# A change to a kernel

A Trainium2 kernel in raw Bass. Each change is traced through the code before it is run; then its result is given, and at the end why.

## The inputs

From the reference program:

~~~python
kernel_name = 'mk_conv_preact_d2_conv_nchw128_r2_3a5c0e'
~~~

The reference program's inputs, by name, type and shape:

~~~text
x: float32 [8, 64, 80, 80]
L0_conv_w_off: float32 [18, 64, 3, 3]
L0_conv_b_off: float32 [18]
L0_conv_w_conv: float32 [64, 64, 3, 3]
L0_conv_b_conv: float32 [64]
L1_conv_gamma: float32 [64]
L1_conv_beta: float32 [64]
L1_conv_w1: float32 [128, 64]
L1_conv_b1: float32 [128]
L1_conv_w2: float32 [64, 128]
L1_conv_b2: float32 [64]
~~~

## The kernel

This version passes the check below. Parts that the changes do not touch are left out, as marked.

~~~python
import itertools
from contextlib import ExitStack
import numpy as np
import concourse.bass as bass
from concourse import mybir
F32 = mybir.dt.float32
BF16 = mybir.dt.bfloat16
F16 = mybir.dt.float16
I32 = mybir.dt.int32
ALU = mybir.AluOpType
ACT = mybir.ActivationFunctionType
AX = mybir.AxisListType
N_IMG, C, H, W = 8, 64, 80, 80
PAIRS = N_IMG // 2
# ... lines 15 to 18 left out
HID = 2 * C
# ... lines 20 to 23 left out
LAST = PAIRS * BANDS
# ... lines 25 to 27 left out
ROWS = 4
CPX = ROWS * W
# ... lines 30 to 38 left out
AHEAD = 64
# ... lines 40 to 100 left out
        self.n += 1
        self.eng.wait_ge(self.sem, self.n)
A_LEAD, D_LAG = 12, 14
# ... lines 104 to 115 stand in the diff
ZFULL = 3000
SPREAD_SLOT = -4
LATE_STEPS = (-13, -12, -11, -10, -9)
# ... lines 119 to 122 left out
def table_bands(s):
# ... lines 124 to 126 left out
    return (i,) if 0 <= i < LAST else ()
def offset_bands(s):
# ... lines 129 to 131 left out
    return (i,) if i < LAST else ()
def pair_at(steps, s, step=0):
    return next((q for q, slots in enumerate(steps) if slots[step] == s), None)
def sums_bands(s):
    return (s - D_LAG,) if D_LAG <= s < D_LAG + LAST else ()
def difference_bands(s):
    i = s + 1 - D_LAG
    if s < LAST - 1:
        return (i,) if i >= 0 else ()
    return tuple(k for k in ((i, i + 1) if s == LAST - 1 else (i + 1,)) if k < LAST)
def ffn_bands(s):
    if s < LAST:
        return sums_bands(s)
    return (FFN_SLOT[s],) if s in FFN_SLOT else ()
def inside_all(i):
    return i if 0 <= i < LAST else None
def program(nc, x_d, x_rows_d, w_off_d, b_off_d, w_conv_d, b_conv_d, gamma_d, beta_d, w1_d, b1_d, w2_d, b2_d, const_d, tables, sums, kmap_d, list_i_d, list_f_d, out_d):
    with ExitStack() as ctx:
# ... lines 150 to 165 left out
        w2_lhs = sb("w2_lhs", [HID, C])
# ... lines 167 to 177 left out
        hid = sb("hid", [P, 2, 2, CPX])
# ... lines 179 to 194 left out
        at = 0
# ... lines 196 to 208 left out
        svs = sb("svs", [P, 2, 28])
# ... lines 210 to 297 left out
        def chunk_of(buf, b, k):
            return buf[:, X0 + (2 * b + k) * CPX:X0 + (2 * b + k + 1) * CPX]
        ps = ctx.enter_context(nc.psum_tensor("ps", [P, 8, 512], F32))
        flat = ps[:, :, :].rearrange("p b n -> p (b n)")
        TURN, CONV, TWO, FFN, SMALL = 0, 2, 4, 6, 7
# ... lines 303 to 307 left out
        grp_in = sem("grp_in"); grp_out = sem("grp_out"); grp_in_a = sem("grp_in_a"); grp_out_a = sem("grp_out_a")
        ln_in = sem("ln_in"); ln_out = sem("ln_out"); ln_in_a = sem("ln_in_a"); ln_out_a = sem("ln_out_a")
# ... lines 310 to 331 left out
        y_ok = sem("y_ok")
        y_tail = [sem(f"y_tail{k}") for k in range(2)]
# ... lines 334 to 339 stand in the diff
        def pair_rows(q, u):
            return BANDS // 2 * (q + 1)
        @block.sync
        def _(sp):
# ... lines 344 to 415 left out
            def store_y(i):
                q, b = divmod(i, BANDS)
                u = i % 2
                sp.wait_ge(y_ok, AHEAD + 2 * i + 2)
                sp.dma_start(out_d[:, q * PX + b * BPX:q * PX + (b + 1) * BPX], y_of(i)).then_inc(y_stored(i)[0], 16)
            def load_maps(q):
                for u in range(2):
                    sp.wait_ge(m_out[u], AHEAD + 16 * 3 * pair_rows(q, u))
                if q == 2:
                    sp.wait_ge(wtok_ok, AHEAD + LAST)
                if q == 3:
                    sp.wait_ge(off_ps, AHEAD + LAST)
# ... lines 428 to 446 left out
            def store_special(q):
                sp.wait_ge(r_done, AHEAD + q + 1)
                for u in range(2):
                    sp.wait_ge(y_out[u], AHEAD + 16 * pair_rows(q, u))
                for slot in range(SLOTS):
                    at = sp.value_load(lst[0:1, slot:slot + 1], min_val=0, max_val=PAIRS * PX - SEG)
                    sp.dma_start(out_d[:, bass.ds(at, SEG)], y_sp[:, slot * SEG:(slot + 1) * SEG]).then_inc(y_fix, 16)
            def all_lists():
                sp.wait_ge(wtok_ok, AHEAD + LAST)
# ... lines 456 to 468 left out
            def map_steps(s):
                q = pair_at(MAPS_STEPS, s)
                if q is not None:
                    load_maps(q)
                q = pair_at(MAPS_STEPS, s, 3)
                if q is not None:
                    store_counts(q)
                q = pair_at(MAPS_STEPS, s, 5)
# ... lines 477 to 480 left out
            for s in range(FIRST_SLOT, LAST):
# ... lines 482 to 502 left out
                for m in sums_bands(s):
                    store_sums(m)
                    store_y(m)
# ... lines 506 to 513 stand in the diff
                        store_sums(i)
                map_steps(s)
# ... lines 516 to 523 stand in the diff
            for counter in (d_ok, z_ps, t_ps, wtok_ok, z_sb, z_high, tok_ok, w_sb, w_ps, x1_ok, m_ps, m_sb, feat_ok, h_sb, f_ps, y_ok, e_ok,
                            r_done, conv_ps, off_ps, *tok_out, *m_out, *z_shift, *y_out, *y_tail):
                pool.sem_inc(counter, AHEAD)
# ... lines 527 to 562 left out
            for n in range(LAST):
# ... lines 564 to 580 left out
        def _(act):
# ... lines 582 to 648 left out
            def features(i):
                q, b = divmod(i, BANDS)
                u, sv = i % 2, svs[:, q % 2]
                src = band_of(xb[q], b)
                act.wait_ge(norm_b, q + 1)
                act.wait_ge(x1_ok, AHEAD + i + 1)
                act.wait_ge(m_ps, AHEAD + 2 * (i - 1 if i > TAIL else i))
                s_out, q_out = features_of(i)
                nc.scalar.activation(s_out, src, ACT.Sign, bias=sv[:, 8:9], scale=sv[:, 7:8])
                nc.scalar.activation(q_out, src, ACT.Square, bias=sv[:, 8:9], scale=sv[:, 7:8])
                act.wait_ge(d_ok, AHEAD + i + 1)
                nc.scalar.activation(difference_of(i), difference_of(i), ACT.Abs, scale=sv[:, 7:8]).then_inc(feat_ok, 1)
            def pixel_sums(i, k):
# ... lines 662 to 664 left out
                nc.scalar.activation(m_band[:, k * CPX:(k + 1) * CPX], ps[0:96, SMALL, 0:CPX], ACT.Copy).then_inc(m_sb, 1)
            def tail_sums(i):
                bank = CONV
                act.wait_ge(m_ps, AHEAD + 2 * i + 2)
                if i == TAIL + 1:
                    for u in range(2):
                        act.wait_ge(tok_out[u], AHEAD + 16 * 4 * ((LAST - BANDS) // 2))
                else:
                    act.wait_ge(m_out[i % 2], AHEAD + 16 * 3 * (i // 2))
                nc.scalar.activation(sums_of(i).rearrange("p (k n) -> p k n", k=2), ps[0:96, bank:bank + 2, 0:CPX], ACT.Copy).then_inc(m_sb, 2)
            def relu(i, k):
                q = i // BANDS
                act.wait_ge(bias_ok, q + 1)
                act.wait_ge(h_ps, 2 * i + k + 1)
                act.wait_ge(f_ps, AHEAD + 2 * i + k - 1)
                for im in range(2):
                    ins = nc.scalar.activation(hid[:, k, im, :], ps[:, hidden_bank(i, k) + im, 0:CPX], ACT.Relu, bias=b1_gain[:, q % 2, im:im + 1])
                ins.then_inc(h_sb, 1)
            def own_term(i):
                q, b = divmod(i, BANDS)
                u, sv = i % 2, svs[:, q % 2]
                act.wait_ge(norm_b, q + 1)
                act.wait_ge(x1_ok, AHEAD + i + 1)
                stored, count = y_stored(i)
                act.wait_ge(stored, AHEAD + 16 * count)
                if in_tail(i):
                    act.wait_ge(conv_ps, AHEAD + 2 * LAST)
                nc.scalar.activation(y_of(i), band_of(xb[q], b), ACT.Identity,
                                     bias=sv[:, 24:25], scale=sv[:, 23:24]).then_inc(e_ok, 1)
# ... lines 694 to 707 left out
            def norm_seeds(batch):
                act.wait_ge(r_dve, batch * 6 + 3)
                nc.scalar.activation(rn[:, 1], rn[:, 0], ACT.Ln, scale=LN_SHIFT).then_inc(ln_r, 1)
                act.wait_ge(ln_r, batch + 1)
                nc.scalar.activation(rn[:, 2], rn[:, 1], ACT.Exp, scale=-0.5).then_inc(r_act, 1)
            def exponents(batch):
                act.wait_ge(r_dve, batch * 6 + 4)
                nc.scalar.activation(sel[:, 0], sim[:, :, :], ACT.Exp).then_inc(r_act, 1)
            def relu_special(batch):
                act.wait_ge(r_pe, batch * 4 + 3)
                for im in range(2):
                    ins = nc.scalar.activation(hid_sp[:, im, :], ps[:, TURN + im, 0:P], ACT.Relu, bias=b1)
                ins.then_inc(r_act, 1)
# ... lines 721 to 726 left out
            def all_special():
# ... lines 728 to 733 left out
                with act.Fori(0, rounds) as i:
# ... lines 735 to 745 left out
                    norm_seeds(batch)
                    exponents(batch)
                    relu_special(batch)
# ... lines 749 to 752 left out
            def seed(q, k):
                sv = svs[:, q % 2]
                a, b = ((4, 6), (11, 12))[k]
                rsqrt_seed(sv[:, a:a + 1], sv[:, 5:6], sv[:, b:b + 1], ln_in, ln_out, 2 * q + k + 1)
            def special_squares(s):
                q = pair_at(SPECIAL_STEPS, s)
                if q is not None:
                    act.wait_ge(list_out, 16 * 2 * (q + 2))
                    squares(q)
            rsqrt_seed(sa[:, 4:5], sa[:, 5:6], sa[:, 6:7], ln_in_a, ln_out_a, 1)
            for s in range(FIRST_SLOT, LAST):
                n, a, a1 = inside_all(s), table_bands(s), table_bands(s + 1)
                norm, norm_in = pair_at(NORM_STEPS, s), NORM_IN_SLOT.get(s)
                for m in sums_bands(s):
                    relu(m, 0)
                    pixel_sums(m, 0)
                special_squares(s)
                if pair_at(SPECIAL_STEPS, s, 1) is not None:
                    norm_seeds(pair_at(SPECIAL_STEPS, s, 1))
                if n is not None:
# ... lines 773 to 780 stand in the diff
                for i in a:
                    if i >= BANDS:
# ... lines 783 to 790 left out
                for m in sums_bands(s):
                    pixel_sums(m, 1)
                if norm is not None:
                    seed(norm, 0)
                for i in a:
                    partial_sums(i)
                if norm_in is not None:
# ... lines 798 to 805 stand in the diff
                    features(i)
                for i in ffn_bands(s + 1):
                    own_term(i)
# ... lines 809 to 812 left out
                    shifts_times_sums(s + 1)
                if pair_at(MAPS_STEPS, s, 5) is not None:
# ... lines 815 to 822 stand in the diff
                        pixel_sums(TAIL, k)
                else:
                    for i in sums_bands(s - 1):
                        if i > TAIL:
# ... lines 827 to 846 stand in the diff
            all_special()
        @block.vector
        def _(v):
# ... lines 850 to 863 left out
            def variance(t, bank, taken, given, count):
                v.wait_ge(taken, count)
                link(nc.vector.tensor_copy(t[:, 2:4], ps[:, bank, 0:2]))
# ... lines 867 to 870 left out
            def refine(t, val, seed, dst, taken, count):
                v.wait_ge(taken, count)
                link(nc.vector.tensor_tensor(t[:, 9:10], seed, seed, ALU.mult))
                link(nc.vector.tensor_tensor(t[:, 9:10], t[:, 9:10], val, ALU.mult))
                link(nc.vector.tensor_scalar(t[:, 9:10], t[:, 9:10], -0.5, 1.5, ALU.mult, ALU.add))
                link(nc.vector.tensor_tensor(dst, t[:, 9:10], seed, ALU.mult))
# ... lines 877 to 910 left out
            def late_setup(step):
# ... lines 912 to 931 left out
                if step == 4:
                    link(nc.vector.tensor_tensor(conv_lhs[:, 1].rearrange("p t c -> p (t c)"), turned[:, 0:TAPS * C],
                                                 conv_lhs[:, 0].rearrange("p t c -> p (t c)"), ALU.subtract))
                    nc.vector.tensor_copy(w2_lhs[:, :], turned[:, TAPS * C + P:]).then_inc(ready, 1)
# ... lines 936 to 1021 left out
            def norm_begin(q):
# ... lines 1023 to 1025 left out
                nc.vector.tensor_copy(sv[:, 18:20], sv[:, 0:2]).then_inc(grp_in, 1)
            def norm_scale(q):
                sv = svs[:, q % 2]
# ... lines 1029 to 1033 left out
                nc.vector.tensor_scalar(sv[:, 11:12], sv[:, 11:12], EPS, None, ALU.add).then_inc(ln_in, 1)
            def norm_gain(q):
                sv = svs[:, q % 2]
# ... lines 1037 to 1047 left out
            def norm_bias(q):
                v.wait_ge(gain_ps, q + 1)
                nc.vector.tensor_scalar(b1_gain[:, q % 2, :], ps[:, FFN:FFN + 2, 0], b1, None, ALU.add).then_inc(bias_ok, 1)
            def difference(i):
# ... lines 1052 to 1059 left out
                v.wait_ge(m_ps, AHEAD + 2 * (n - 3 if n >= TAIL + 2 else n - 1))
# ... lines 1061 to 1066 left out
                                               in1=band_of(xb[q], b), op0=ALU.mult, op1=ALU.add).then_inc(d_ok, 1)
            def output(i, k):
                u = i % 2
# ... lines 1070 to 1076 stand in the diff
                link(nc.vector.tensor_reduce(mm[:, 0:2], df, AX.X, ALU.max))
                link(nc.vector.tensor_reduce(mm[:, 4:6], df, AX.X, ALU.min))
                nc.vector.tensor_scalar(mm[:, 2:4], mm[:, 4:6], -1.0, None, ALU.mult).then_inc(sm_dve, 1)
# ... lines 1080 to 1147 left out
            def listed(q):
# ... lines 1149 to 1151 left out
                st_f, st_i, bank = list_f[q], list_i[q], map_bank(q)
# ... lines 1153 to 1184 left out
            def norms(batch, link):
# ... lines 1186 to 1189 left out
            def similarities(batch, link):
                v.wait_ge(r_act, batch * 5 + 3)
                link(nc.vector.tensor_scalar(rn[:, 2], rn[:, 2], LN_SHIFT ** 0.5, None, ALU.mult))
                for _ in range(2):
                    link(nc.vector.tensor_tensor(rn[:, 3], rn[:, 2], rn[:, 2], ALU.mult))
                    link(nc.vector.tensor_tensor(rn[:, 3], rn[:, 3], rn[:, 0], ALU.mult))
                    link(nc.vector.tensor_scalar(rn[:, 3], rn[:, 3], -0.5, 1.5, ALU.mult, ALU.add))
                    link(nc.vector.tensor_tensor(rn[:, 2], rn[:, 2], rn[:, 3], ALU.mult))
                link(nc.vector.tensor_tensor(rn[:, 4], rn[:, 5], rn[:, 2], ALU.mult))
                nc.vector.tensor_tensor(sim[:].rearrange("p i j -> p j i"), rn[:, 4],
                                        rn[:, 2, GEN // 2, :].unsqueeze(1).broadcast_to([P, GEN, 2]), ALU.mult).then_inc(r_dve, 1)
                v.wait_ge(r_dve, batch * 6 + 4)
            def ranks(batch, link):
                s_i = sim[:].unsqueeze(2).broadcast_to([P, 2, GEN, GEN])
                s_j = sim[:].unsqueeze(3).broadcast_to([P, 2, GEN, GEN])
                link(nc.vector.tensor_tensor(cmp[:, 0], s_i, s_j, ALU.is_gt))
                link(nc.vector.tensor_tensor(cmp[:, 1], s_i, s_j, ALU.is_equal))
                low = const("lower")
                for im in range(2):
                    link(nc.vector.tensor_tensor(cmp[:, 1, im].rearrange("p a b -> p (a b)"),
                                                 cmp[:, 1, im].rearrange("p a b -> p (a b)"), low, ALU.mult))
                link(nc.vector.tensor_tensor(cmp[:, 0], cmp[:, 0], cmp[:, 1], ALU.add))
                link(nc.vector.tensor_reduce(sel[:, 1], cmp[:, 0], AX.X, ALU.add))
                v.wait_ge(counts_in, (batch + 1) * (16 * SLOTS))
                link(nc.vector.tensor_tensor(sel[:, 2], sel[:, 1],
                                             counts_b[:, :].unsqueeze(2).broadcast_to([P, 2, GEN]), ALU.is_lt))
            def weights(batch, link):
# ... lines 1217 to 1224 left out
            def aggregate(batch, link):
# ... lines 1226 to 1236 left out
            def special_output(batch):
                v.wait_ge(r_pe, batch * 4 + 4)
                v.wait_ge(lst_ok, 1)
                nc.vector.tensor_tensor(y_sp[:, :], ps[:, SMALL, 0:P], x_sp[:], ALU.add).then_inc(r_done, 1)
            def all_special():
                v.wait_ge(y_fix, 16 * SLOTS * (PAIRS - 1))
                rounds = v.value_load(runs[0:1, 0:1], min_val=1, max_val=NSEG // SLOTS * PAIRS)
                with v.Fori(0, rounds) as i:
# ... lines 1245 to 1254 left out
                    norms(batch, rlink)
                    similarities(batch, rlink)
                    ranks(batch, rlink)
                    weights(batch, rlink)
                    aggregate(batch, rlink)
                    special_output(batch)
# ... lines 1261 to 1272 left out
            def at_begin(s):
                for step, work in ((2, counts), (4, ranked), (5, listed)):
                    if pair_at(MAPS_STEPS, s, step) is not None:
                        work(pair_at(MAPS_STEPS, s, step))
# ... lines 1277 to 1287 stand in the diff
                        work(pair_at(MAPS_STEPS, s, step))
            def at_end(s):
                for step, work in ((0, extremes), (2, marks)):
                    if pair_at(MAPS_STEPS, s, step) is not None:
                        work(pair_at(MAPS_STEPS, s, step))
            for s in range(FIRST_SLOT, LAST):
                n, a, r = inside_all(s), table_bands(s), inside_all(s - 2)
                norm, norm_in = pair_at(NORM_STEPS, s), NORM_IN_SLOT.get(s)
# ... lines 1296 to 1300 left out
                at_begin(s)
# ... lines 1302 to 1309 left out
                if n is not None:
                    link(add_columns(n))
# ... lines 1312 to 1319 stand in the diff
                    variance(sa, SMALL, grp_out_a, ln_in_a, norm_in + 1)
                if pair_at(NORM_STEPS, s, 1) is not None:
                    norm_bias(pair_at(NORM_STEPS, s, 1))
                in_middle(s)
# ... lines 1324 to 1327 left out
                for m in ffn_bands(s):
                    output(m, 0)
                for i in difference_bands(s):
                    both_differences(i)
                if norm is not None:
                    norm_scale(norm)
# ... lines 1334 to 1338 left out
                for m in ffn_bands(s):
                    output(m, 1)
                if r is not None:
# ... lines 1342 to 1349 stand in the diff
                for i in offset_bands(s - 1):
                    if i % 5 == 4 and i >= BANDS:
# ... lines 1352 to 1358 left out
            for s in range(LAST, END_SLOT):
                f, norm = ffn_bands(s - 1) if s > LAST else (), pair_at(NORM_STEPS, s)
# ... lines 1361 to 1389 stand in the diff
        def _(pe):
            pe.wait_ge(c_in, 16)
            ident = const("ident")
            read = {TURN: None, CONV: None, TWO: None, FFN: None, SMALL: None}
            def take(bank):
                if read[bank]:
                    pe.wait_ge(*read[bank])
            def late_setup():
                pe.wait_ge(ready, 2)
                take(TURN)
# ... lines 1400 to 1403 left out
                read[TURN] = (ready, 3)
            def group_mean(t, taken, given, count, seen, seen_count):
                pe.wait_ge(taken, count)
                take(SMALL)
                nc.tensor.matmul(ps[:, SMALL, 0:2], const("group"), t[:, 18:20], start=True, stop=True).then_inc(given, 1)
                read[SMALL] = (seen, seen_count)
            def gain_bias(q):
                sv = svs[:, q % 2]
                pe.wait_ge(norm_b, q + 1)
                take(FFN)
                take(SMALL)
                for im in range(2):
                    a = slice(im * C, (im + 1) * C)
                    ins = nc.tensor.matmul(ps[:, FFN + im, 0:1], w1_dup[a, :], sv[a, 16:17], start=True, stop=True)
                ins.then_inc(gain_ps, 1)
                read[FFN] = read[SMALL] = (bias_ok, q + 1)
            def partial_sums(i):
                bank = sums_bank(i)
                pe.wait_ge(g_ok, i + 1)
                take(bank)
                for k in range(2):
                    ins = nc.tensor.matmul(ps[:, bank + k, 0:CPX], off_lhs[:, :], normal_of(i)[:, k * CPX:(k + 1) * CPX],
                                           start=True, stop=True)
                ins.then_inc(z_ps, 1)
                read[bank] = (z_sb, AHEAD + i + 1)
            def tokens(i):
                pe.wait_ge(g_ok, i + 1)
                take(TURN)
# ... lines 1432 to 1435 left out
            def offsets(i):
# ... lines 1437 to 1453 left out
                read[FFN] = (pos_ok, i + 1)
            def turn_back(n):
                pe.wait_ge(wtok_ok, AHEAD + n + 1)
                take(TURN)
                for im in range(2):
                    for t in range(TILES):
                        k = im * TILES + t
                        ins = nc.tensor.transpose(flat[:, TURN * 512 + k * C:TURN * 512 + (k + 1) * C].bitcast(F16),
                                                  wsplit[:, t, im].rearrange("p a c -> p (a c)"), ident_h[:, :])
                ins.then_inc(w_ps, 1)
                read[TURN] = (w_sb, AHEAD + n + 1)
# ... lines 1465 to 1484 left out
            def hidden(i, k):
                q, b = divmod(i, BANDS)
                TWO = hidden_bank(i, k)
                pe.wait_ge(gain_ok, q + 1)
                pe.wait_ge(x1_ok, AHEAD + i + 1)
                take(TWO)
                for im in range(2):
                    a = slice(im * C, (im + 1) * C)
                    ins = nc.tensor.matmul(ps[:, TWO + im, 0:CPX], w1_gain[a, q % 2, :], chunk_of(xb[q], b, k)[a, :], start=True, stop=True)
# ... lines 1494 to 1505 stand in the diff
                take(SMALL)
                part = slice(k * CPX, (k + 1) * CPX)
                nc.tensor.matmul(ps[0:32, SMALL, 0:CPX], const("blk"), difference_of(i)[:, part], start=True, stop=True)
                for j in range(2):
                    nc.tensor.matmul(ps[32:64, SMALL, 0:CPX], hash_lhs[:, j, :], s_band[:, part], start=(j == 0), stop=(j == 1))
                nc.tensor.matmul(ps[64:96, SMALL, 0:CPX], blk_bf[:, :], q_band[:, part], start=True, stop=True).then_inc(m_ps, 1)
                read[SMALL] = (m_sb, AHEAD + 2 * i + k + 1)
            def tail_sums(i):
                bank = CONV
                s_in, q_in = features_of(i)
                pe.wait_ge(feat_ok, AHEAD + i + 1)
                take(bank)
                for k in range(2):
                    part = slice(k * CPX, (k + 1) * CPX)
                    nc.tensor.matmul(ps[0:32, bank + k, 0:CPX], const("blk"), difference_of(i)[:, part], start=True, stop=True)
                    for j in range(2):
                        nc.tensor.matmul(ps[32:64, bank + k, 0:CPX], hash_lhs[:, j, :], s_in[:, part], start=(j == 0), stop=(j == 1))
                    nc.tensor.matmul(ps[64:96, bank + k, 0:CPX], blk_bf[:, :], q_in[:, part], start=True, stop=True).then_inc(m_ps, 1)
                read[bank] = (m_sb, AHEAD + 2 * i + 2)
            def small_step(q, step):
                SMALL = map_bank(q)
                pe.wait_ge(sm_dve, 5 * q + step)
                take(SMALL)
                if step == 1:
                    nc.tensor.transpose(ps[0:4, SMALL, 0:H], mm[:, 0:4], const("ident", H)[:, 0:H]).then_inc(sm_pe, 1)
                    read[SMALL] = (sm_dve, 5 * q + 2)
                elif step == 2:
                    nc.tensor.matmul(ps[0:H, SMALL, 0:4], const("one", 4).broadcast_to([4, H]), diag[:, 0:4], start=True, stop=True).then_inc(sm_pe, 1)
                    read[SMALL] = (kmap_ok, q + 1)
                elif step == 3:
                    nc.tensor.matmul(ps[0:H, SMALL, 0:SPR], const("ident", H)[:, 0:H], seg[:, 0], start=True, stop=False)
                    nc.tensor.matmul(ps[0:H, SMALL, 0:SPR], const("pair", H), seg[:, 1], start=False, stop=True).then_inc(sm_pe, 1)
                    read[SMALL] = (sm_dve, 5 * q + 4)
                elif step == 4:
# ... lines 1540 to 1542 left out
                    read[SMALL] = (sm_dve, 5 * q + 5)
                elif step == 5:
# ... lines 1545 to 1553 left out
                    read[SMALL] = (lst_ok, q + 1)
# ... lines 1555 to 1564 left out
            def spread_weights(batch):
                pe.wait_ge(r_dve, batch * 6 + 5)
                pe.wait_ge(lst_ok, 1)
                for j in range(GEN):
                    ins = nc.tensor.matmul(ps[:, (TURN, TURN + 1, SMALL)[j // 3], (j % 3) * P:(j % 3 + 1) * P],
                                           wrep[:, j].rearrange("p i c -> p (i c)"), ident, start=True, stop=True)
                ins.then_inc(r_pe, 1)
            def hidden_special(batch):
                pe.wait_ge(r_dve, batch * 6 + 6)
                pe.wait_ge(lst_ok, 1)
                for im in range(2):
                    a = slice(im * C, (im + 1) * C)
                    ins = nc.tensor.matmul(ps[:, TURN + im, 0:P], w1_dup[a, :], agg0[a, :], start=True, stop=True)
                ins.then_inc(r_pe, 1)
            def second_special(batch):
                pe.wait_ge(r_act, batch * 5 + 5)
                pe.wait_ge(lst_ok, 1)
                for im in range(2):
                    ins = nc.tensor.matmul(ps[im * C:(im + 1) * C, SMALL, 0:P], w2_lhs[:, :], hid_sp[:, im, :], start=True, stop=True)
                ins.then_inc(r_pe, 1)
            def all_special():
                take(TURN)
                take(SMALL)
                pe.wait_ge(lst_ok, PAIRS)
                rounds = pe.value_load(runs[0:1, 0:1], min_val=1, max_val=NSEG // SLOTS * PAIRS)
                with pe.Fori(0, rounds) as i:
                    batch = i + (PAIRS - 1)
                    patch_dots(batch)
                    spread_weights(batch)
# ... lines 1594 to 1603 stand in the diff
                if pair_at(NORM_STEPS, s, 1) is not None:
                    gain_bias(pair_at(NORM_STEPS, s, 1))
# ... lines 1606 to 1612 stand in the diff
                    read[TURN] = (r_act, q * 5 + 5)
            def at_end(s):
                for at, step in ((1, 2), (3, 4), (4, 5)):
                    if pair_at(MAPS_STEPS, s, at) is not None:
                        small_step(pair_at(MAPS_STEPS, s, at), step)
                q = pair_at(SPECIAL_STEPS, s)
                if q is not None:
# ... lines 1620 to 1632 stand in the diff
                    read[SMALL] = (r_done, AHEAD + q + 1)
            def spread_scales():
                pe.wait_ge(spread_ok, 1)
                take(SMALL)
                nc.tensor.matmul(ps[:, SMALL, 0:2 * P], const("one").broadcast_to([P, P]), spread_in, start=True, stop=True).then_inc(spread_ok, 1)
                read[SMALL] = (spread_ok, 3)
            group_mean(sa, grp_in_a, grp_out_a, 1, ln_in_a, 1)
            pe.wait_ge(off_ok, 1)
            for s in range(FIRST_SLOT, LAST):
                n, c1, c0 = inside_all(s), inside_all(s - 2), inside_all(s - 1)
                a = table_bands(s)
                for m in sums_bands(s):
                    hidden(m, 0)
# ... lines 1646 to 1651 stand in the diff
                    second(m, 0)
                if s == -1:
# ... lines 1654 to 1657 left out
                for m in sums_bands(s):
# ... lines 1659 to 1667 left out
                for m in sums_bands(s):
                    second(m, 1)
# ... lines 1670 to 1675 left out
            for s in range(LAST, END_SLOT):
                if s == LAST:
                    convolve(LAST - 2, 1)
                    hidden(TAIL, 0)
                    pixel_sums(TAIL, 0)
                    convolve(LAST - 1, 0)
                    convolve(LAST - 1, 1)
                    read[CONV] = (x1_ok, AHEAD + LAST)
# ... lines 1684 to 1699 stand in the diff
        "L1_conv_w1", "L1_conv_b1", "L1_conv_w2", "L1_conv_b2"]
def first_rows(x):
    rows = np.zeros((2, IMG_ENTRIES, 2, C), np.float32)
    for im in range(2):
# ... lines 1704 to 1732 left out
~~~

## The check

Each version is built for the chip and then run in the instruction-level simulator with its race detector on. The run must end, and the outputs must be finite and agree with the reference within bounds. A version can fail by a data race, a semaphore race, a deadlock, NaN or inf, wrong values, a read of memory that it has not written, or a refusal by the build. The simulator fills memory that was never written with NaN and refuses most reads of bytes that still belong to an earlier tile. The race detector takes semaphore waits and drains, with what follows from them, as order. Queue order serves between TensorE's matmuls and transposes, except in the row-tile case below; on another engine it does not order a compute instruction's write after an earlier compute instruction's read, whatever the distance. It also counts as data races, when nothing orders them, two engines on one PSUM bank and 32-partition quadrant, reads included; two matmuls from different row tiles of one tiling mode into one bank and quadrant; and two Pool instructions in which different Q7 cores both read or both write the same 16 partitions, the cores being counted from each operand's start partition. A wait on an engine's compute instruction covers its earlier compute instructions. Most reads of SBUF or PSUM bytes last written under another tensor's name are refused, padding included.

## Change 1, to the kernel above

~~~diff
--- before.py
+++ after.py
@@ -104,12 +104,12 @@
 NORM_IN_SLOT = {-2: 1, BANDS - 3: 2, 2 * BANDS - 3: 3}
 STATS_SLOT = {-8: (1, 0, 3), -7: (1, 3, 6), -6: (1, 6, 10), -5: (1, 10, 12), -4: (1, 12, 14), -3: (1, 14, 16), 3: (2, 0, 4), 4: (2, 4, 8), 5: (2, 8, 12), 6: (2, 12, 16), 13: (3, 0, 4), 14: (3, 4, 8), 15: (3, 8, 12), 16: (3, 12, 16)}
 LOAD_SLOT = {2: 1, 3: BANDS}
-FIRST_SLOT, END_SLOT = -14, 63
+FIRST_SLOT, END_SLOT = -14, 66
 NORM_STEPS = ((12, 13), (22, 23), (32, 33), (41, 42))
-MAPS_STEPS = ((24, 25, 26, 27, 28, 29), (34, 35, 36, 37, 38, 39), (44, 45, 46, 47, 48, 49), (55, 57, 58, 60, 61, 62))
-SPECIAL_STEPS = ((30, 31, 32, 33, 34), (41, 42, 44, 45, 46), (50, 51, 53, 55, 56))
+MAPS_STEPS = ((24, 25, 26, 27, 28, 29), (34, 35, 36, 37, 38, 39), (44, 45, 46, 47, 48, 49), (55, 57, 58, 60, 63, 64))
+SPECIAL_STEPS = ((30, 31, 31, 32, 33, 33, 34), (41, 42, 42, 44, 45, 45, 46), (50, 51, 52, 54, 55, 56, 63))
 TAIL = 26
-FFN_SLOT = {40: 26, 41: 27, 42: 28, 44: 29, 45: 30, 47: 31, 49: 32, 51: 33, 54: 34, 55: 35, 57: 36, 58: 37, 60: 38, 61: 39}
+FFN_SLOT = {40: 26, 43: 27, 44: 28, 46: 29, 48: 30, 49: 31, 52: 32, 55: 33, 56: 34, 57: 35, 59: 36, 62: 37, 63: 38, 64: 39}
 LIST = 2560
 SHIFTS = [3 + 3 * (b % ZRING == 0 and b > 0) + 3 * (b % ZRING == ZRING - 1) + (b == 0) + (b == BANDS - 1) for b in range(BANDS)]
 WHOLE = 2 * BANDS
@@ -334,6 +334,8 @@
         y_out = [sem(f"y_out{k}") for k in range(2)]
         def hidden_bank(i, k):
             return TURN if i >= TAIL and k else TWO
+        def output_bank(i, k):
+            return TURN if i >= TAIL and k else FFN
         def map_bank(q):
             return CONV if q == PAIRS - 1 else SMALL
         block = ctx.enter_context(nc.Block())
@@ -506,8 +508,8 @@
                 for i in a:
                     if i < WHOLE or i % BANDS > 0:
                         shift_taps(i)
-                if pair_at(SPECIAL_STEPS, s, 4) is not None:
-                    store_special(pair_at(SPECIAL_STEPS, s, 4))
+                if pair_at(SPECIAL_STEPS, s, 6) is not None:
+                    store_special(pair_at(SPECIAL_STEPS, s, 6))
             for s in range(LAST, END_SLOT):
                 if s > LAST:
                     for i in sums_bands(s - 1):
@@ -516,8 +518,8 @@
                 if s > LAST:
                     for i in ffn_bands(s - 1):
                         store_y(i)
-                if pair_at(SPECIAL_STEPS, s, 4) is not None:
-                    store_special(pair_at(SPECIAL_STEPS, s, 4))
+                if pair_at(SPECIAL_STEPS, s, 6) is not None:
+                    store_special(pair_at(SPECIAL_STEPS, s, 6))
             all_lists()
         @block.gpsimd
         def _(pool):
@@ -773,8 +775,8 @@
                     high_part(n)
                 for m in sums_bands(s):
                     relu(m, 1)
-                if pair_at(SPECIAL_STEPS, s, 3) is not None:
-                    relu_special(pair_at(SPECIAL_STEPS, s, 3))
+                if pair_at(SPECIAL_STEPS, s, 4) is not None:
+                    relu_special(pair_at(SPECIAL_STEPS, s, 4))
                 for i in a1:
                     if i < BANDS:
                         normalised(i)
@@ -798,8 +800,8 @@
                     rsqrt_seed(sa[:, 4:5], sa[:, 5:6], sa[:, 6:7], ln_in_a, ln_out_a, norm_in + 1)
                 if n is not None:
                     to_ring(n)
-                if pair_at(SPECIAL_STEPS, s, 1) is not None:
-                    exponents(pair_at(SPECIAL_STEPS, s, 1))
+                if pair_at(SPECIAL_STEPS, s, 2) is not None:
+                    exponents(pair_at(SPECIAL_STEPS, s, 2))
                 if norm is not None:
                     seed(norm, 1)
                 for i in sums_bands(s + 1):
@@ -815,8 +817,6 @@
                     first_patches(pair_at(MAPS_STEPS, s, 5))
             for s in range(LAST, END_SLOT):
                 f, norm = ffn_bands(s), pair_at(NORM_STEPS, s)
-                if pair_at(SPECIAL_STEPS, s, 3) is not None:
-                    relu_special(pair_at(SPECIAL_STEPS, s, 3))
                 if s == LAST:
                     for k in range(2):
                         relu(TAIL, k)
@@ -827,20 +827,22 @@
                             tail_sums(i)
                     if norm is not None:
                         seed(norm, 0)
-                    for m in f:
-                        relu(m, 0)
-                        relu(m, 1)
-                special_squares(s)
-                if pair_at(SPECIAL_STEPS, s, 1) is not None:
-                    norm_seeds(pair_at(SPECIAL_STEPS, s, 1))
-                if norm is not None:
-                    seed(norm, 1)
+                        seed(norm, 1)
                 for i in sums_bands(s + 1):
                     features(i)
                 for i in ffn_bands(s + 1):
                     own_term(i)
+                if s > LAST:
+                    for m in f:
+                        relu(m, 0)
+                        relu(m, 1)
+                if pair_at(SPECIAL_STEPS, s, 4) is not None:
+                    relu_special(pair_at(SPECIAL_STEPS, s, 4))
+                special_squares(s)
                 if pair_at(SPECIAL_STEPS, s, 1) is not None:
-                    exponents(pair_at(SPECIAL_STEPS, s, 1))
+                    norm_seeds(pair_at(SPECIAL_STEPS, s, 1))
+                if pair_at(SPECIAL_STEPS, s, 2) is not None:
+                    exponents(pair_at(SPECIAL_STEPS, s, 2))
                 q = pair_at(MAPS_STEPS, s, 5)
                 if q is not None and q < PAIRS - 1:
                     first_patches(q)
@@ -1070,7 +1072,7 @@
                 v.wait_ge(f_ps, AHEAD + 2 * i + k + 1)
                 v.wait_ge(e_ok, AHEAD + i + 1)
                 y = y_of(i)[:, k * CPX:(k + 1) * CPX]
-                nc.vector.tensor_tensor(y, ps[:, FFN, 0:CPX], y, ALU.add).then_inc(y_ok, 1)
+                nc.vector.tensor_tensor(y, ps[:, output_bank(i, k), 0:CPX], y, ALU.add).then_inc(y_ok, 1)
             def extremes(q):
                 v.wait_ge(maps_in, 16 * 4 * (q + 1))
                 df = all_maps[q][:, 0]
@@ -1277,11 +1279,11 @@
                 q = pair_at(SPECIAL_STEPS, s)
                 if q is not None:
                     products(q, svr[:, q, 2:3], link)
-                for step, work in ((1, norms), (2, weights), (3, aggregate)):
+                for step, work in ((1, norms), (3, weights), (4, aggregate)):
                     if pair_at(SPECIAL_STEPS, s, step) is not None:
                         work(pair_at(SPECIAL_STEPS, s, step), link)
-                if pair_at(SPECIAL_STEPS, s, 4) is not None:
-                    special_output(pair_at(SPECIAL_STEPS, s, 4))
+                if pair_at(SPECIAL_STEPS, s, 6) is not None:
+                    special_output(pair_at(SPECIAL_STEPS, s, 6))
             def in_middle(s):
                 for step, work in ((1, spread), (3, chosen)):
                     if pair_at(MAPS_STEPS, s, step) is not None:
@@ -1312,8 +1314,8 @@
                     add_rows(n)
                 if r is not None:
                     residual(r)
-                if pair_at(SPECIAL_STEPS, s, 1) is not None:
-                    similarities(pair_at(SPECIAL_STEPS, s, 1), link)
+                if pair_at(SPECIAL_STEPS, s, 2) is not None:
+                    similarities(pair_at(SPECIAL_STEPS, s, 2), link)
                 if norm is not None:
                     variance(svs[:, norm % 2], SMALL, grp_out, ln_in, norm + 1)
                 if norm_in is not None:
@@ -1342,8 +1344,8 @@
                     measure(r)
                     if r % BANDS == BANDS - 1:
                         norm_begin(r // BANDS)
-                if pair_at(SPECIAL_STEPS, s, 1) is not None:
-                    ranks(pair_at(SPECIAL_STEPS, s, 1), link)
+                if pair_at(SPECIAL_STEPS, s, 2) is not None:
+                    ranks(pair_at(SPECIAL_STEPS, s, 2), link)
                 if norm is not None:
                     norm_gain(norm)
                 at_end(s)
@@ -1361,29 +1363,32 @@
                 if s == LAST:
                     residual(LAST - 2)
                     measure(LAST - 2)
-                at_begin(s)
                 if norm is not None:
                     variance(svs[:, norm % 2], SMALL, grp_out, ln_in, norm + 1)
-                if pair_at(NORM_STEPS, s, 1) is not None:
-                    norm_bias(pair_at(NORM_STEPS, s, 1))
-                in_middle(s)
+                early = any(pair_at(*at) is not None for at in ((SPECIAL_STEPS, s, 4), (SPECIAL_STEPS, s, 6), (MAPS_STEPS, s, 2)))
+                if early:
+                    at_begin(s)
                 for m in f:
                     output(m, 0)
+                    output(m, 1)
                 if norm is not None:
                     norm_scale(norm)
                 for i in difference_bands(s):
                     both_differences(i)
+                if not early:
+                    at_begin(s)
+                if pair_at(NORM_STEPS, s, 1) is not None:
+                    norm_bias(pair_at(NORM_STEPS, s, 1))
+                in_middle(s)
                 if s == LAST:
                     residual(LAST - 1)
                     measure(LAST - 1)
                     norm_begin(PAIRS - 1)
                 if norm is not None:
                     norm_gain(norm)
-                for m in f:
-                    output(m, 1)
-                if pair_at(SPECIAL_STEPS, s, 1) is not None:
-                    similarities(pair_at(SPECIAL_STEPS, s, 1), link)
-                    ranks(pair_at(SPECIAL_STEPS, s, 1), link)
+                if pair_at(SPECIAL_STEPS, s, 2) is not None:
+                    similarities(pair_at(SPECIAL_STEPS, s, 2), link)
+                    ranks(pair_at(SPECIAL_STEPS, s, 2), link)
                 at_end(s)
             all_special()
         @block.tensor
@@ -1494,12 +1499,13 @@
                 ins.then_inc(h_ps, 1)
                 read[TWO] = (h_sb, AHEAD + 2 * i + k + 1)
             def second(i, k):
+                bank = output_bank(i, k)
                 pe.wait_ge(h_sb, AHEAD + 2 * i + k + 1)
-                take(FFN)
+                take(bank)
                 for im in range(2):
-                    ins = nc.tensor.matmul(ps[im * C:(im + 1) * C, FFN, 0:CPX], w2_lhs[:, :], hid[:, k, im, :], start=True, stop=True)
+                    ins = nc.tensor.matmul(ps[im * C:(im + 1) * C, bank, 0:CPX], w2_lhs[:, :], hid[:, k, im, :], start=True, stop=True)
                 ins.then_inc(f_ps, 1)
-                read[FFN] = (y_ok, AHEAD + 2 * i + k + 1)
+                read[bank] = (y_ok, AHEAD + 2 * i + k + 1)
             def pixel_sums(i, k):
                 u = i % 2
                 pe.wait_ge(feat_ok, AHEAD + i + 1)
@@ -1594,10 +1600,11 @@
                     hidden_special(batch)
                     second_special(batch)
                     pe.wait_ge(r_done, i + (AHEAD + PAIRS))
+            def output_mean(s):
+                q = pair_at(NORM_STEPS, s)
+                if q is not None:
+                    group_mean(svs[:, q % 2], grp_in, grp_out, q + 1, ln_in, 2 * q + 1)
             def after_first(s):
-                if pair_at(NORM_STEPS, s) is not None:
-                    q = pair_at(NORM_STEPS, s)
-                    group_mean(svs[:, q % 2], grp_in, grp_out, q + 1, ln_in, 2 * q + 1)
                 if s in NORM_IN_SLOT:
                     q = NORM_IN_SLOT[s]
                     group_mean(sa, grp_in_a, grp_out_a, q + 1, ln_in_a, q + 1)
@@ -1606,7 +1613,10 @@
                 for step in (1, 3):
                     if pair_at(MAPS_STEPS, s, step) is not None:
                         small_step(pair_at(MAPS_STEPS, s, step), step)
-                q = pair_at(SPECIAL_STEPS, s, 3)
+                if s < LAST:
+                    special_hidden(s)
+            def special_hidden(s):
+                q = pair_at(SPECIAL_STEPS, s, 4)
                 if q is not None:
                     take(TURN)
                     hidden_special(q)
@@ -1620,13 +1630,15 @@
                     take(SMALL)
                     patch_dots(q)
                     read[SMALL] = (r_dve, q * 6 + 3)
-                q = pair_at(SPECIAL_STEPS, s, 2)
+                q = pair_at(SPECIAL_STEPS, s, 3)
                 if q is not None:
                     take(TURN)
                     take(SMALL)
                     spread_weights(q)
                     read[TURN] = read[SMALL] = (r_dve, q * 6 + 6)
-                q = pair_at(SPECIAL_STEPS, s, 3)
+                if s >= LAST:
+                    special_hidden(s)
+                q = pair_at(SPECIAL_STEPS, s, 5)
                 if q is not None:
                     take(SMALL)
                     second_special(q)
@@ -1646,6 +1658,7 @@
                     pixel_sums(m, 0)
                 if c1 is not None:
                     convolve(c1, 1)
+                output_mean(s)
                 after_first(s)
                 for m in sums_bands(s):
                     hidden(m, 1)
@@ -1684,16 +1697,16 @@
                     hidden(TAIL, 1)
                     pixel_sums(TAIL, 1)
                 else:
-                    after_first(s)
+                    output_mean(s)
                     for m in ffn_bands(s - 1):
                         second(m, 0)
+                        second(m, 1)
+                    after_first(s)
                     for i in sums_bands(s):
                         tail_sums(i)
                     for m in ffn_bands(s):
                         hidden(m, 0)
                         hidden(m, 1)
-                    for m in ffn_bands(s - 1):
-                        second(m, 1)
                 at_end(s)
             all_special()
 _INS = ["x", "L0_conv_w_off", "L0_conv_b_off", "L0_conv_w_conv", "L0_conv_b_conv", "L1_conv_gamma", "L1_conv_beta",
~~~

### Trace

1. The diff, in order.
- Tables: `END_SLOT` 63→66. The last `MAPS_STEPS` row ends 60, 63, 64. `SPECIAL_STEPS` goes from five to seven steps. `FFN_SLOT` gets new slots for bands 27 to 39.
- `output_bank(i, k)`: TURN (bank 0) for i >= 26 and k = 1, else FFN (bank 6).
- SP: `store_special` is keyed on step 6.
- Act, both loops: `relu_special` on step 4, `exponents` on step 2. In the tail, both seeds come first, then features, own_term, relu, relu_special, squares, norm_seeds, exponents.
- Vector: `output` reads the new bank. Weights, aggregate and special_output take steps 3, 4, 6; similarities and ranks take step 2. The tail is reordered with `early`.
- PE: `second` uses the new bank and is issued in pairs. `output_mean` is split off. `special_hidden` moves to at_end in the tail. Spread is on step 3 and second_special on step 5.

2. Table coverage. The highest band is 39 and D_LAG is 14, so BANDS = 10 and LAST = 40. `FFN_SLOT` names 26 to 39 once each, ascending. Band 39 has slot 64; PE, Vector and SP handle it at 65 through `ffn_bands(s - 1)`, and `range(LAST, 66)` includes 65. Act's `own_term` uses `ffn_bands(s + 1)`, so it takes 26 at slot 39, 27 at 42 and 39 at 63. No band is lost.

3. Does any special step lack a consumer? Pair 0 is (30,31,31,32,33,33,34). Norms and similarities are at 31, weights at 32, aggregate, hidden and second at 33, output at 34. In the first loop `special_hidden` still ends after_first because of `if s < LAST`. This equals the old schedule. Pair 1 is 41, 42, 42, 44, 45, 45, 46, also the old one. Pair 2 really splits: 50, 51, 52, 54, 55, 56, 63. r_pe is raised by patch, spread, hidden and second in that order, as the waits +3 and +4 expect.

4. TURN in the tail. `hidden(i,1)` writes banks 0 and 1 and sets `read[TURN] = (h_sb, AHEAD+2i+2)`. `second(i,1)` waits for that same h_sb value, so relu has read both banks; it writes bank 0 and sets `(y_ok, AHEAD+2i+2)`. The next `hidden(.,1)` waits for it. For i = 26, h_sb and f_ps reach AHEAD+54, output(26,1) makes y_ok AHEAD+54, and hidden(27,1) at slot 43 takes that value. Is bank 1 covered by a y_ok wait? Its reader was relu, already waited for by second. No two engines meet in bank 0 or 1.

5. Specials in TURN between hidden and second. Slot 44 has hidden(28) then spread_weights(1): `take(TURN)` waits for relu(28,1), then `read[TURN] = read[SMALL] = (r_dve, 12)`. In slot 45, second(28,1) waits for r_dve 12, which is aggregate(1). If Vector ran output(28) first, that would hang, but `early` holds for SPECIAL step 4, so `at_begin(45)` runs aggregate first. Then special_hidden takes y_ok of band 28 from Vector 45, relu_special runs on Act 45, and second_special waits r_act 10. At 45 it also takes SMALL after small_step(2, 2), so it waits kmap_ok 3. Vector 46 is early, with `counts` before `special_output`; the body raising kmap_ok is left out, but the slots here match the old ones.

6. Pair 2. Spread at PE 54 takes y_ok of band 32, met at Vector 53. Hidden(33,1) at 55 takes r_dve 18, met by the early at_begin at 55. special_hidden at the end of 55 takes h_sb of (33,1). Act 55 runs relu(33) before `relu_special(2)`, so it is met. Second(33,1) at 56 takes r_act 15. Act 56 runs own_term(35) before relu(34), which needs y(33) stored if two buffers rotate: output(33) is first on Vector 56, its f_ps comes from PE 56, and its relu was Act 55. SP 56 has no map step. No cycle.

7. SMALL from 56 to 63. `second_special(2)` leaves `(r_done, AHEAD+3)`, raised only at Vector 63. Does PE take SMALL in between? The map steps for q = 3 use CONV, second uses FFN and TURN, and no pixel_sums remain. The only later take is in all_special. At 63 `early` is true through step 6, and special_output needs r_pe 12 from PE 56. It closes.

8. Norm step, slots 41 and 42. Act now runs `seed(norm, 1)` straight after seed 0 and needs ln_in 8 from norm_scale. Vector 41 runs variance, output(26), norm_scale. Output(26) needs own_term(26) from Act 39, relu(26) from Act 40, and second at PE 41, which follows output_mean. Nothing there needs Act 41 past seed 0. In slot 42 gain_bias takes SMALL with (r_dve, 9), that is norms(1). Vector 42 runs `at_begin` before `norm_bias`, so norms comes first and gain_ps follows. FFN holds y_ok AHEAD+53, already met. norm_bias reads banks 6 and 7 under gain_ps, and both are recorded as bias_ok.

9. Differences moved ahead of at_begin. Difference(30) on Vector 42 waits m_ps around AHEAD+54 (n - 3 = 27 bands), met by pixel_sums of band 26 at slot 40. The features(30) that reads it needs `norm_gain(3)`, issued at Vector 41. Features(30) on Act 43 gets its d_ok. Tail_sums(28) on PE 42 sits behind gain_bias, which hangs on squares(1) from Act 41 and patch_dots from PE 41; neither waits on it.

10. own_term before relu, other tight places. Own_term(39) on Act 63 needs y(35), whose output is Vector 58, from relu(35) on Act 57 and second on PE 58; SP 58 stores it. Own_term(31) on 48 needs no earlier y stored; y(29) is stored on SP 47 after store_counts(2), which needs counts(2) on Vector 46, fed by small_step 2 at PE 45. Own_term(38) on 62 needs y(34), stored on SP 57. All sit in earlier slots.

11. Last map steps. Small step 4 is PE 60, ranked Vector 63 at_begin, small step 5 PE 63 at_end, listed Vector 64 after output(38). PE 63's hidden(38,1) takes y_ok of (37,1) from Vector 63. No loop. At 58 `early` puts counts(3) before output(35); counts needs small step 2 at PE 57, behind hidden(35,1), which takes y_ok of band 34, issued first on Vector 57.

12. Late readers of special buffers. `store_special(2)` now reads `lst` at SP 63 and special_output reads x_sp at 63. The tail guard `q < PAIRS - 1` keeps first_patches(3) from reloading. Act's all_special waits are left out, so its guard on x_sp and lst cannot be read; Vector's all_special waits for y_fix of three batches. SP's own q = 3 list work is at slot 64, after the store. svs index 1 and b1_gain index 1 are rewritten for pair 3 long after pair 1.

13. Legality. `second(i,1)` writes 320 fp32 columns into one bank with start=True, and its column halves match the old layout. Vector reads one PSUM operand plus SBUF. Both are legal.

14. Weighing. No race or cycle appears in the printed lines. The riskiest new access is second(i,1) and its output in bank TURN amid spread and hidden_special; `take(bank)` with `read[bank] = (y_ok, ...)` and the `early` order close it. What remains is the unseen loading in all_special. The forecast is a pass.

Verdict before the run: it passes the check (chance of passing: 83 in 100).

### Result

The version passed the check. It also gave the right result on a Trainium2 chip.

## Why change 1 passed

A near version deadlocked:

~~~text
DeadlockException: Deadlock detected!
simulate(): machine quiescent with 18 timeline(s) still parked — deadlock:
  Core 0: DVE waits for PE, PE waits for DVE.
  The program has branches, so an instruction said to be still to come may never run.
  Core 0: DVE is stuck at I-8727 (TensorScalarPtr, kernel.py:1052): gain_ps (Sem141) is 3 and must be >= 4. PE I-15114 (Matmult, kernel.py:1418) would add 1, but comes 1 instruction after I-15113, where PE is stuck.
[cut]
~~~

From that version to this one (the hunks that bear on the fault; 17 others are left out):

~~~diff
--- before.py
+++ after.py
@@ -1366,6 +1366,7 @@
                 if norm is not None:
                     variance(svs[:, norm % 2], SMALL, grp_out, ln_in, norm + 1)
-                if pair_at(NORM_STEPS, s, 1) is not None:
-                    norm_bias(pair_at(NORM_STEPS, s, 1))
+                early = any(pair_at(*at) is not None for at in ((SPECIAL_STEPS, s, 4), (SPECIAL_STEPS, s, 6), (MAPS_STEPS, s, 2)))
+                if early:
+                    at_begin(s)
                 for m in f:
                     output(m, 0)
@@ -1375,5 +1376,8 @@
                 for i in difference_bands(s):
                     both_differences(i)
-                at_begin(s)
+                if not early:
+                    at_begin(s)
+                if pair_at(NORM_STEPS, s, 1) is not None:
+                    norm_bias(pair_at(NORM_STEPS, s, 1))
                 in_middle(s)
                 if s == LAST:
~~~

The place most easily broken is slot 42, where the fourth norm and pair 1's special work meet in bank SMALL. At the end of PE slot 41, `patch_dots(q)` for q = 1 leaves `read[SMALL] = (r_dve, q * 6 + 3)`, which is r_dve 9. In slot 42, `gain_bias(3)` runs `take(SMALL)` and so needs norms(1), which Vector issues inside `at_begin(42)`.

The version holds because the tail places `norm_bias` after both possible calls of `at_begin`. Norms(1) is then issued before Vector waits for gain_ps.

The near version called `norm_bias` straight after `variance` and ran `at_begin(s)` only after the outputs and differences. Its message has DVE waiting for "gain_ps (Sem141) is 3 and must be >= 4" while PE is stuck at I-15113, one instruction before the Matmult that would add 1. The message does not print PE's own wait; r_dve 9 is the likely one, since `take(FFN)` needs only band 26's output from Vector slot 41. The kernel before the change also called `at_begin(s)` ahead of `norm_bias`, which protected it. The deciding rule comes from the code: each engine issues its list in order, so a wait cannot stand before that engine's own work which its setter needs.

The trace in hindsight. The forecast was right. Step 8 decided it: it gives r_dve 9 as norms(1) and shows `at_begin` before `norm_bias`, the order that the near version lacked. Step 6 guesses two rotating y buffers, step 5 leans on left-out `counts`, and step 12 leaves the `all_special` guards unseen; the pass settles these doubts for the tested run.

To carry over. When per-slot work is reordered on one in-order engine, take every wait moved earlier, list what the setting engine must take first, the last `read[bank]` entry included, and check that none of it is issued later on the waiting engine.
